# A change to a kernel

A Trainium2 kernel in Tile for eight cores. Each change is traced through the code before it is run; then its result is given, and at the end why.

## The inputs

From the reference program:

~~~python
kernel_name = 'mk_xattn_ffn_d1_seqx_r2_6088c4'
~~~

The reference program's inputs, by name, type and shape, before any split over the cores:

~~~text
x: bfloat16 [2, 2048, 512]
ctx_1024: bfloat16 [2, 128, 512]
mask_Bx1xSxS2_fk0: bfloat16 [2, 1, 2048, 128]
L0_xattn_wq_w: bfloat16 [512, 512]
L0_xattn_wq_b: bfloat16 [512]
L0_xattn_wk_w: bfloat16 [512, 512]
L0_xattn_wk_b: bfloat16 [512]
L0_xattn_wv_w: bfloat16 [512, 512]
L0_xattn_wv_b: bfloat16 [512]
L0_xattn_wo_w: bfloat16 [512, 512]
L0_xattn_wo_b: bfloat16 [512]
L0_ffn_w_freq_real: bfloat16 [512, 512]
L0_ffn_w_freq_imag: bfloat16 [512, 512]
L0_ffn_bias: bfloat16 [512]
~~~

## The kernel

This version passes the check below.

~~~python
import numpy as np
import concourse.bass as bass
import concourse.tile as tile
from concourse import mybir
from concourse.kernels.custom_comms.operand import get_peer_info
from concourse.libnrt import PhysicalAddress, logical_to_physical_core_id
from concourse.masks import make_identity
BF = mybir.dt.bfloat16
F32 = mybir.dt.float32
ACT = mybir.ActivationFunctionType
ALU = mybir.AluOpType
ENG = mybir.EngineType
D = 512
H = 16
HD = 32
ROWS = 512
KEYS = 128
N_CORES = 8
TINY = 1e-36
WARM = 8
LOAD = dict(
    x0=2800, x1=2800, wq=4400, cs=4800, x2=5600, x3=5600, bqk=5650, wk=7200, ms=7950, wv=9550,
    wr=11150, ft=11750, wi=13350, bo=13750, gt=15350, wo=16950, bf=17350,
)
EPS = 1e-5
def input_shard_spec():
    rows = ("core_b", "hbm")
    return {
        "x": ("core_a", rows, None),
        "ctx_1024": ("core_a", None, None),
        "mask_Bx1xSxS2_fk0": ("core_a", None, rows, None),
    }
def _bf16(a):
    import jax.numpy as jnp
    return np.asarray(jnp.asarray(a.astype(np.float32)).astype(jnp.bfloat16))
def _tables():
    k = np.arange(D)
    ang = 2.0 * np.pi * ((k[:, None] * k[None, :]) % D) / D
    C, S = np.cos(ang), np.sin(ang)
    f = np.zeros((4, 128, 2, 2, 192))
    g = np.zeros((2, 128, 4, 512))
    for nb in range(4):
        for par in range(2):
            n = slice(nb * 128 + par, nb * 128 + 128, 2)
            t = np.concatenate([S[:256, n], C[:256, n], -S[:256, n]], axis=1)
            f[nb, :, :, par] = t.reshape(2, 128, 192).transpose(1, 0, 2)
    for jh in range(2):
        j = slice(jh * 256, jh * 256 + 256)
        t = np.concatenate([C[:, j], -S[:, j]], axis=1) / D
        g[jh] = t.reshape(4, 128, 512).transpose(1, 0, 2)
    return _bf16(f), _bf16(g)
ORDER = [
    "ct", "st0", "st1", "rs0", "xh0", "rs1", "xt0", "xh1", "st2", "xe0:ACT", "xt1", "pb", "rs2",
    "pbe:ACT", "q0", "cte:DVE", "st3", "xh2", "xe1:ACT", "q0e:ACT", "k", "mt", "ke:DVE", "rs3",
    "xt2", "xh3", "mte:ACT", "s1", "s0", "e1", "q1", "xe2:DVE", "nz1", "e0", "xt3", "nz0",
    "q1e:ACT", "fr1", "pc1:Pool", "xe3:ACT", "fi0", "v", "ve:ACT", "s3", "pc0:Pool", "q3", "fr0",
    "pa0:Pool", "pa1:Pool", "e3", "nz3", "pb1:Pool", "s2", "fi1", "q3e:ACT", "e2", "q2", "pv1",
    "nz2", "pa3:Pool", "q2e:ACT", "pc3:DVE", "s5", "pb3:Pool", "u00", "xb1", "s4", "u10", "e5",
    "rc1", "pc2:DVE", "pv3", "pb2:Pool", "nz5", "rc3", "u01", "pb0:Pool", "nt1", "s7", "pa2:Pool",
    "e4", "nt3", "ue0:ACT", "pc5:Pool", "nz4", "pv2", "pb5:Pool", "e7", "rc2", "pc4:Pool", "pv0",
    "u11", "pa5:DVE", "rc0", "nt2", "ue1:ACT", "pa4:Pool", "nz7", "nt0", "s6", "a1", "e6", "pv5",
    "pb4:Pool", "m", "rc5", "pv4", "pb7:Pool", "nz6", "rc4", "ae1:ACT", "pc7:Pool", "me:ACT", "b1",
    "nt5", "nt4", "pa7:DVE", "a2", "pv7", "xb2", "ae2:ACT", "x11", "ga", "xb0", "rc7", "a0", "b2",
    "pa6:DVE", "xf1:DVE", "pb6:DVE", "nt7", "pc6:DVE", "ag", "ae0:ACT", "b0", "x12", "pv6", "x10",
    "xf0:Pool", "rc6", "nt6", "c2", "ce2:ACT", "c0", "a3", "ce0:ACT", "ae3:DVE", "c1", "mo2", "mo0",
    "xb3", "ce1:DVE", "b3", "nm0", "d0", "nm2", "mo1", "sq0", "x13", "l20", "c3", "r20", "xf2:Pool",
    "sq2", "xf3:Pool", "l22", "y0", "nm1", "d2", "sq1", "ce3:DVE", "mo3", "l21", "d1", "r22", "nm3",
    "y2", "sq3", "r21", "d3", "y1", "z0", "l23", "z1", "o0", "z2", "r23", "y3", "z3", "o3", "o1",
    "o2",
]
class Plan:
    def __init__(self):
        self.t = {}
    def add(self, name, eng, dur, deps=(), emit=None, at=0, take=None, give=(), alt=None):
        assert name not in self.t, name
        self.t[name] = dict(
            name=name, eng=eng, dur=dur, deps=list(deps), emit=emit, at=at, take=take,
            give=list(give), alt=alt,
        )
    def order(self):
        assert {e.split(":")[0] for e in ORDER} == set(self.t)
        return ORDER
def kernel(tc, ins, outs):
    nc = tc.nc
    x = ins["x"][:, :, :][0].rearrange("(t p) d -> p t d", p=128)
    ctx = ins["ctx_1024"][:, :, :][0]
    mask = ins["mask_Bx1xSxS2_fk0"][:, :, :, :][0, 0].rearrange("(t p) k -> p t k", p=128)
    out = outs[0][:, :, :].rearrange("b s d -> (b s) d")
    ftab_np, gtab_np = _tables()
    ftab = nc.inline_tensor(ftab_np, name="ftab")
    gtab = nc.inline_tensor(gtab_np, name="gtab")
    def wview(name):
        return ins[name][:, :].rearrange("(kb p) d -> p kb d", p=128)
    with (
        tc.tile_pool(name="const", bufs=1) as cp,
        tc.tile_pool(name="work", bufs=2) as wp,
        tc.tile_pool(name="small", bufs=4) as sp,
        tc.tile_pool(name="psc", bufs=2, space=bass.MemoryType.PSUM) as psc,
        tc.tile_pool(name="pctx", bufs=2, space=bass.MemoryType.PSUM) as pctx,
        tc.tile_pool(name="pgen", bufs=2, space=bass.MemoryType.PSUM) as pgen,
        tc.manual_schedule(
            engines={ENG.PE, ENG.Activation, ENG.DVE, ENG.Pool, ENG.SP}
        ),
    ):
        xs = cp.tile([128, 4, D], BF, name="xs")
        cs = cp.tile([128, D], BF, name="cs")
        bqk = cp.tile([8, 128], BF, name="bqk")
        wk = cp.tile([128, 4, D], BF, name="wk")
        wq = cp.tile([128, 4, D], BF, name="wq")
        ms = cp.tile([128, 4, KEYS], BF, name="ms")
        wv = cp.tile([128, 4, D], BF, name="wv")
        bv = cp.tile([1, D], BF, name="bv")
        wr = cp.tile([128, 4, D], BF, name="wr")
        wi = cp.tile([128, 4, D], BF, name="wi")
        bo = cp.tile([128, D], BF, name="bo")
        bf = cp.tile([128, D], BF, name="bf")
        ft = cp.tile([128, 2, 2, 192], BF, name="ft")
        gt = cp.tile([128, 4, 512], BF, name="gt")
        wo = cp.tile([128, 4, D], BF, name="wo")
        nc.sync.dma_start(xs[:, 0:2], x[:, 0:2])
        nc.scalar.dma_start(wq[:], wview("L0_xattn_wq_w"))
        nc.scalar.preload_act_table_set("natural_log_exp_and_others")
        nc.sync.dma_start(cs[:], ctx[:, :])
        nc.sync.dma_start(xs[:, 2:4], x[:, 2:4])
        nc.sync.dma_start(bqk[0:4, :], ins["L0_xattn_wq_b"][:].rearrange("(a b) -> a b", b=128))
        nc.sync.dma_start(bqk[4:8, :], ins["L0_xattn_wk_b"][:].rearrange("(a b) -> a b", b=128))
        nc.sync.dma_start(wk[:], wview("L0_xattn_wk_w"))
        nc.sync.dma_start(ms[:], mask)
        nc.sync.dma_start(bv[:], ins["L0_xattn_wv_b"][:].rearrange("(a b) -> a b", a=1))
        nc.sync.dma_start(wv[:], wview("L0_xattn_wv_w"))
        def load_freq(t, name):
            w = wview(name)
            nc.gpsimd.memset(t[0:1, 0], 0.0)
            nc.sync.dma_start(t[1:128, 0], w[1:128, 0])
            nc.sync.dma_start(t[:, 1:4], w[:, 1:4])
        load_freq(wr, "L0_ffn_w_freq_real")
        pid = nc.sync.partition_id()
        nc.sync.dma_start(
            ft[:], ftab[:, :, :, :, :][bass.ds(pid // 2, 1)].rearrange("a p k r n -> (a p) k r n")
        )
        load_freq(wi, "L0_ffn_w_freq_imag")
        nc.sync.dma_start(bo[:], ins["L0_xattn_wo_b"][:].partition_broadcast(128))
        nc.sync.dma_start(
            gt[:], gtab[:, :, :, :][bass.ds(pid % 2, 1)].rearrange("a p k n -> (a p) k n")
        )
        nc.sync.dma_start(wo[:], wview("L0_xattn_wo_w"))
        nc.sync.dma_start(bf[:], ins["L0_ffn_bias"][:].partition_broadcast(128))
        tiny = cp.tile([128, 128], BF, name="tiny")
        nc.vector.memset(tiny[:], TINY)
        epst = cp.tile([128, 1], F32, name="epst")
        nc.vector.memset(epst[:], EPS)
        mean_w = cp.tile([128, 1], BF, name="mean_w")
        nc.vector.memset(mean_w[:], -1.0 / D)
        one = cp.tile([1, 128], BF, name="one")
        nc.vector.memset(one[:], 1.0)
        va = cp.tile([128, H, HD + 1], BF, name="va")
        nc.vector.memset(va[:], 1.0)
        ident = cp.tile([128, 128], BF, name="ident")
        make_identity(nc, ident[:])
        def keep_warm(n):
            w = psc.tile([128, 512], F32, name="warm", tag="sps")
            for _ in range(n):
                nc.tensor.matmul(
                    w[:], tiny[:], va[:].rearrange("p h d -> p (h d)")[:, 0:512],
                    start=True, stop=True,
                )
        def transposes(src, pool=pgen, tag="gen"):
            pt = pool.tile([128, len(src), 128], BF, name="pt", tag=tag)
            for i, s in enumerate(src):
                nc.tensor.transpose(pt[:, i], s, ident[:])
            return pt
        def blocks(ap):
            return [ap[:, i * 128 : (i + 1) * 128] for i in range(4)]
        def phys(logical):
            return PhysicalAddress.from_phys(logical_to_physical_core_id(logical))
        def engines(src, dst):
            return bin(get_peer_info(src, dst).peer_dma_mask).count("1")
        def sb(name, shape, dtype=BF):
            return cp.tile(shape, dtype, name=name)
        bT = sb("bT", [128, 8], F32)
        cT = sb("cT", [128, 4, KEYS])
        xh = sb("xh", [128, 4, D])
        xT = sb("xT", [128, 4, ROWS])
        qT = sb("qT", [128, 4, ROWS])
        kT = sb("kT", [128, 4, KEYS])
        mT = sb("mT", [128, 4, 128])
        xb = sb("xb", [128, 4, D], F32)
        ctl = sb("ctl", [128, 4, D])
        x1 = sb("x1", [128, 4, D])
        x1b = sb("x1b", [128, 4, D], F32)
        ys = sb("ys", [128, 4, D])
        sdr = sb("sdr", [128, 2, 2, D])
        sdi = sb("sdi", [128, 2, 2, D])
        uT = sb("uT", [128, 4, 256])
        msl = sb("msl", [128, 256])
        mall = sb("mall", [128, N_CORES, 256])
        rx = sb("rx", [128, 4, N_CORES - 1, D])
        P = Plan()
        ps, tl = {}, {}
        def small(name):
            tl[name] = sp.tile([128, 1], F32, name=name, tag=name.rstrip("0123456789"))
            return tl[name]
        def copy_out(dst, src):
            def emit(eng):
                if eng == "ACT":
                    nc.scalar.copy(dst(), src())
                else:
                    nc.vector.tensor_copy(dst(), src())
            return emit
        def evac(name, src, dst, dep=None, act=478, dve=331, view=lambda ap: ap, first="ACT"):
            d = {"ACT": act, "DVE": dve}
            P.add(
                name, first, d[first], [dep or src],
                copy_out(dst, lambda: view(ps[src][:])), give=[src], alt=d,
            )
        def transpose_piece(name, src, pool=pgen, tag="gen"):
            def emit():
                ps[name] = transposes(src(), pool, tag)
            return emit
        P.add("ct", "PE", 430, emit=transpose_piece("ct", lambda: blocks(cs)), at=LOAD["cs"], take="gen")
        evac("cte", "ct", lambda: cT[:])
        def emit():
            ps["pb"] = pctx.tile([128, 8], BF, name="pb", tag="cps")
            nc.tensor.transpose(ps["pb"][:], bqk[:], ident[0:8, 0:8])
        P.add("pb", "PE", 60, emit=emit, at=LOAD["bqk"], take="cps")
        evac("pbe", "pb", lambda: bT[:], act=58, dve=70)
        def emit():
            ps["k"] = pgen.tile([128, 4, KEYS], F32, name="kps", tag="gen")
            for d in range(4):
                for k in range(4):
                    nc.tensor.matmul(
                        ps["k"][:, d], wk[:, k, d * 128 : (d + 1) * 128], cT[:, k],
                        start=(k == 0), stop=(k == 3),
                    )
        P.add("k", "PE", 986, ["cte"], emit, at=LOAD["wk"], take="gen")
        def add_bias(dst, src, b0, n, width):
            nc.vector.tensor_tensor(
                dst, src, bT[:, b0 : b0 + n].unsqueeze(2).broadcast_to([128, n, width]), ALU.add
            )
        def bias_evac(name, src, dst, b0, n, width, first):
            def emit(eng):
                if eng == "DVE":
                    add_bias(dst, ps[src][:], b0, n, width)
                else:
                    for i in range(n):
                        nc.scalar.activation(
                            dst[:, i], ps[src][:, i], ACT.Identity, bias=bT[:, b0 + i : b0 + i + 1]
                        )
            d = {"DVE": 602, "ACT": n * (144 + int(width * 0.833))}
            P.add(name, first, d[first], [src, "pbe"], emit, give=[src], alt=d)
        bias_evac("ke", "k", kT[:], 4, 4, KEYS, "DVE")
        def emit():
            ps["v"] = pgen.tile([128, D], F32, name="vps", tag="gen")
            for k in range(4):
                nc.tensor.matmul(ps["v"][:], cT[:, k], wv[:, k], start=(k == 0), stop=False)
            nc.tensor.matmul(ps["v"][:], one[:], bv[:], start=False, stop=True)
        P.add("v", "PE", 1310, ["cte"], emit, at=LOAD["wv"], take="gen")
        evac(
            "ve", "v", lambda: va[:, :, 0:HD], dve=602,
            view=lambda ap: ap.rearrange("p (h d) -> p h d", h=H),
        )
        P.add(
            "mt", "PE", 264, emit=transpose_piece("mt", lambda: [ms[:, t] for t in range(4)], pctx, "cps"),
            at=LOAD["ms"], take="cps",
        )
        evac("mte", "mt", lambda: mT[:])
        for t in range(4):
            def emit(t=t):
                st = sp.tile([128, 6], F32, name="st", tag="st")
                nc.vector.bn_stats(st[:], xs[:, t])
                tl["mv", t] = sp.tile([128, 2], F32, name="mv", tag="mv")
                nc.vector.bn_aggr(tl["mv", t][:], st[:])
            P.add(f"st{t}", "DVE", 810, emit=emit, at=LOAD[f"x{t}"])
            def emit(t=t):
                nc.scalar.activation(small(f"lnx{t}")[:], tl["mv", t][:, 1:2], ACT.Ln, bias=epst[:])
                nc.scalar.activation(small(f"rsx{t}")[:], tl[f"lnx{t}"][:], ACT.Exp, scale=-0.5)
            P.add(f"rs{t}", "ACT", 430, [f"st{t}"], emit)
            def emit(t=t):
                nc.vector.tensor_scalar(
                    xh[:, t], xs[:, t], tl["mv", t][:, 0:1], tl[f"rsx{t}"][:], ALU.subtract, ALU.mult
                )
            P.add(f"xh{t}", "DVE", 323, [f"rs{t}"], emit)
            P.add(
                f"xt{t}", "PE", 264, [f"xh{t}"],
                transpose_piece(f"xt{t}", lambda t=t: blocks(xh[:, t]), pctx, "cps"), take="cps",
            )
            evac(f"xe{t}", f"xt{t}", lambda t=t: xT[:, :, t * 128 : (t + 1) * 128])
        def q_piece(name, r0, n, blks):
            def emit():
                ps[name] = pgen.tile([128, len(blks), n], F32, name="qps", tag="gen")
                for i, db in enumerate(blks):
                    for k in range(4):
                        nc.tensor.matmul(
                            ps[name][:, i], wq[:, k, db * 128 : (db + 1) * 128], xT[:, k, r0 : r0 + n],
                            start=(k == 0), stop=(k == 3),
                        )
            P.add(
                name, "PE", 1050, [f"xe{t}" for t in range(r0 // 128, (r0 + n) // 128)], emit,
                at=LOAD["wq"], take="gen",
            )
        q_piece("q0", 0, 128, range(4))
        bias_evac("q0e", "q0", qT[:, :, 0:128], 0, 4, 128, "DVE")
        q_piece("q1", 128, 128, range(4))
        bias_evac("q1e", "q1", qT[:, :, 128:256], 0, 4, 128, "DVE")
        q_piece("q2", 256, 256, range(0, 2))
        bias_evac("q2e", "q2", qT[:, 0:2, 256:512], 0, 2, 256, "ACT")
        q_piece("q3", 256, 256, range(2, 4))
        bias_evac("q3e", "q3", qT[:, 2:4, 256:512], 2, 2, 256, "ACT")
        for t in range(4):
            P.add(
                f"xb{t}", "Pool", 1105, [], at=LOAD["bo"],
                emit=lambda t=t: nc.gpsimd.tensor_tensor(xb[:, t], xs[:, t], bo[:], ALU.add),
            )
        for nm, w, sd in (("r", wr, sdr), ("i", wi, sdi)):
            for par, op in enumerate((ALU.add, ALU.subtract)):
                P.add(
                    f"f{nm}{par}", "DVE", 602, [], at=LOAD["w" + nm],
                    emit=lambda w=w, sd=sd, par=par, op=op: nc.vector.tensor_tensor(
                        sd[:, par], w[:, 0:2], w[:, 2:4], op
                    ),
                )
        for op in range(2):
            for o in range(2):
                def emit(op=op, o=o):
                    if o == 0:
                        ps[f"u{op}0"] = pgen.tile([128, 2, 2, 64, 2], F32, name="ups", tag="gen")
                    c = op * 2 + o
                    ob = slice(c * 128, (c + 1) * 128)
                    for par in range(2):
                        dst = ps[f"u{op}0"][:, o, :, :, par]
                        for k in range(2):
                            nc.tensor.matmul(
                                dst, sdr[:, par, k, ob], ft[:, k, par, 64:192],
                                start=(k == 0), stop=False,
                            )
                        for k in range(2):
                            nc.tensor.matmul(
                                dst, sdi[:, par, k, ob], ft[:, k, par, 0:128],
                                start=False, stop=(k == 1),
                            )
                deps = ["fr0", "fr1", "fi0", "fi1"] if o == 0 else [f"u{op}0"]
                P.add(
                    f"u{op}{o}", "PE", 470, deps, emit, at=LOAD["ft"], take="gen" if o == 0 else None
                )
            evac(
                f"ue{op}", f"u{op}0", lambda op=op: uT[:, op * 2 : op * 2 + 2], dep=f"u{op}1", dve=602,
                view=lambda ap: ap.rearrange("p o c n r -> p o (c n r)"),
            )
        def emit():
            ps["m"] = pgen.tile([128, 256], F32, name="mps", tag="gen")
            for o in range(4):
                nc.tensor.matmul(ps["m"][:], uT[:, o, 0:128], gt[:, o, 0:256], start=(o == 0), stop=False)
                nc.tensor.matmul(ps["m"][:], uT[:, o, 128:256], gt[:, o, 256:512], start=False, stop=(o == 3))
        P.add("m", "PE", 1048, ["ue0", "ue1"], emit, at=LOAD["gt"], take="gen")
        evac("me", "m", lambda: msl[:], act=264, dve=335)
        cc_of = []
        def emit():
            cc = cc_of[0]
            for arm in tc.SwitchCoreId([ENG.Pool], n=128):
                rank = arm.logical % N_CORES
                base = arm.logical - rank
                nrecv = 0
                for off in range(1, N_CORES):
                    to = phys(base + (rank + off) % N_CORES)
                    peer = get_peer_info(arm.pa, to)
                    cc.remote_dma(
                        mall[:, rank], msl[:], remote_sem=cc.sems[0],
                        pid=peer.peer_pid, routing_id=peer.peer_routing_id,
                        dma_engine_mask=peer.peer_dma_mask, local_sem=cc.sems[5],
                    )
                    nrecv += engines(to, arm.pa)
                nc.gpsimd.tensor_copy(mall[:, rank], msl[:])
                cc.wait_inc(cc.sems[0], nrecv, acquire=[mall[:]])
        P.add("ga", "Pool", 1000, ["me"], emit)
        P.add("ag", "AG", 3500, ["ga"])
        for i in range(8):
            t, gp = divmod(i, 2)
            def emit(i=i, t=t, gp=gp):
                ps[f"s{i}"] = psc.tile([128, 2, 4, 128], F32, name="sps", tag="sps")
                for blk in range(4):
                    for g in range(2):
                        pr = slice((gp * 2 + g) * 32, (gp * 2 + g) * 32 + 32)
                        nc.tensor.matmul(
                            ps[f"s{i}"][:, g, blk], kT[pr, blk], qT[pr, blk, t * 128 : (t + 1) * 128],
                            start=True, stop=True,
                        )
            q = {0: ["q0e"], 1: ["q1e"], 2: ["q2e", "q3e"], 3: ["q2e", "q3e"]}[t]
            P.add(f"s{i}", "PE", 373, ["ke"] + q, emit, take="sps")
            def emit(i=i):
                tl[f"e{i}"] = wp.tile([128, 8, 128], BF, name="e", tag="e", bufs=8)
                nc.scalar.activation(
                    tl[f"e{i}"][:], ps[f"s{i}"][:].rearrange("p g b r -> p (g b) r"),
                    ACT.Exp, scale=float(HD) ** -0.5,
                )
            P.add(f"e{i}", "ACT", 904, [f"s{i}"], emit)
            def emit(i=i, t=t):
                tl[f"nz{i}"] = wp.tile([128, 8, 128], BF, name="nz", tag="nz", bufs=8)
                nc.vector.scalar_tensor_tensor(
                    tl[f"nz{i}"][:], ps[f"s{i}"][:].rearrange("p g b r -> p (g b) r"), 0.0,
                    mT[:, t].unsqueeze(1).broadcast_to([128, 8, 128]),
                    ALU.not_equal, ALU.mult,
                )
                tl[f"p{i}"] = wp.tile([128, 8, 128], BF, name="p", tag="p", bufs=8)
            P.add(f"nz{i}", "DVE", 1135, [f"e{i}", "mte"], emit, give=[f"s{i}"])
            for nm, a, b, first in (("pa", 0, 2, "DVE"), ("pb", 2, 4, "Pool"), ("pc", 4, 8, "Pool")):
                def emit(eng, i=i, a=a, b=b):
                    e = nc.vector if eng == "DVE" else nc.gpsimd
                    e.tensor_tensor(
                        tl[f"p{i}"][:, a:b], tl[f"e{i}"][:, a:b], tl[f"nz{i}"][:, a:b], ALU.mult
                    )
                d = {"DVE": 67 + (b - a) * 67, "Pool": 60 + (b - a) * 262}
                P.add(f"{nm}{i}", first, d[first], [f"nz{i}"], emit, alt=d)
            def emit(i=i, gp=gp):
                cps = ps[f"pv{i}"] = pctx.tile([128, 4, 2, HD + 1], F32, name="cps", tag="cps")
                vg = va[:].rearrange("p (b r) d -> p b r d", r=4)[:, :, gp * 2 : gp * 2 + 2]
                nc.tensor.matmul(cps[:], tiny[:], vg, start=True, stop=False, skip_group_check=True)
                for g in range(2):
                    for blk in range(4):
                        nc.tensor.matmul(
                            cps[:, blk, g], tl[f"p{i}"][:, g * 4 + blk], vg[:, blk, g],
                            start=False, stop=(g == 1 and blk == 3), skip_group_check=True,
                        )
            P.add(f"pv{i}", "PE", 436, [f"pa{i}", f"pb{i}", f"pc{i}", "ve"], emit, take="cps")
            def emit(i=i):
                tl[f"rc{i}"] = sp.tile([128, 4, 2], F32, name="rc", tag="rc")
                nc.vector.reciprocal(tl[f"rc{i}"][:], ps[f"pv{i}"][:, :, :, HD])
            P.add(f"rc{i}", "DVE", 115, [f"pv{i}"], emit)
            def emit(i=i, t=t, gp=gp):
                nc.vector.tensor_tensor(
                    ctl[:, t].rearrange("p (b r d) -> p b r d", b=4, r=4)[:, :, gp * 2 : gp * 2 + 2],
                    ps[f"pv{i}"][:, :, :, 0:HD],
                    tl[f"rc{i}"][:].unsqueeze(3).broadcast_to([128, 4, 2, HD]),
                    ALU.mult,
                )
            P.add(f"nt{i}", "DVE", 335, [f"rc{i}"], emit, give=[f"pv{i}"])
        def send(t):
            cc = cc_of[0]
            for arm in tc.SwitchCoreId([ENG.Pool, ENG.SP], n=128):
                rank = arm.logical % N_CORES
                base = arm.logical - rank
                root = phys(base)
                if t == 0:
                    nsent = sum(
                        engines(arm.pa, phys(base + (rank + off) % N_CORES))
                        for off in range(1, N_CORES)
                    )
                    cc.wait_inc(
                        cc.sems[5], nsent, acquire_for_writing=[msl[:]], block_collective=True
                    )
                if rank:
                    peer = get_peer_info(arm.pa, root)
                    cc.remote_dma(
                        rx[:, t, rank - 1], ys[:, t], remote_sem=cc.sems[1 + t],
                        pid=peer.peer_pid, routing_id=peer.peer_routing_id,
                        dma_engine_mask=peer.peer_dma_mask,
                    )
                else:
                    total = sum(engines(phys(base + r_), root) for r_ in range(1, N_CORES))
                    cc.wait_inc(cc.sems[1 + t], total, acquire=[rx[:, t]])
                    ov = out.rearrange("(c t p) d -> t p c d", t=4, p=128)
                    nc.sync.dma_start(ov[t][:, 0], ys[:, t])
                    nc.sync.dma_start(ov[t][:, 1:8], rx[:, t])
        for t in range(4):
            P.add(
                f"a{t}", "PE", 264, [f"nt{2 * t}", f"nt{2 * t + 1}"],
                transpose_piece(f"a{t}", lambda t=t: blocks(ctl[:, t])), take="gen",
            )
            tl[f"ae{t}"] = cp.tile([128, 4, 128], BF, name=f"cTt{t}")
            evac(f"ae{t}", f"a{t}", lambda t=t: tl[f"ae{t}"][:])
            def emit(t=t):
                ps[f"b{t}"] = pgen.tile([128, D], F32, name="ops", tag="gen")
                for k in range(4):
                    nc.tensor.matmul(
                        ps[f"b{t}"][:], tl[f"ae{t}"][:, k], wo[:, k], start=(k == 0), stop=(k == 3)
                    )
            P.add(f"b{t}", "PE", 1052, [f"ae{t}"], emit, at=LOAD["wo"], take="gen")
            P.add(
                f"x1{t}", "DVE", 602, [f"b{t}", f"xb{t}"],
                lambda t=t: nc.vector.tensor_tensor(x1[:, t], ps[f"b{t}"][:], xb[:, t], ALU.add),
                give=[f"b{t}"],
            )
            P.add(
                f"xf{t}", "Pool", 1105, [f"x1{t}"],
                lambda eng, t=t: (nc.vector if eng == "DVE" else nc.gpsimd).tensor_tensor(
                    x1b[:, t], x1[:, t], bf[:], ALU.add
                ),
                at=LOAD["bf"], alt={"Pool": 1105, "DVE": 602},
            )
            P.add(
                f"c{t}", "PE", 264, [f"x1{t}"],
                transpose_piece(f"c{t}", lambda t=t: blocks(x1[:, t])), take="gen",
            )
            tl[f"ce{t}"] = cp.tile([128, 4, 128], BF, name=f"x1T{t}")
            evac(f"ce{t}", f"c{t}", lambda t=t: tl[f"ce{t}"][:])
            def emit(t=t):
                ps[f"mo{t}"] = pctx.tile([128, 1], F32, name="nmean_ps", tag="cps")
                for k in range(4):
                    nc.tensor.matmul(
                        ps[f"mo{t}"][:], tl[f"ce{t}"][:, k], mean_w[:], start=(k == 0), stop=(k == 3)
                    )
            P.add(f"mo{t}", "PE", 76, [f"ce{t}"], emit, take="cps")
            P.add(
                f"nm{t}", "ACT", 52, [f"mo{t}"],
                lambda t=t: nc.scalar.copy(small(f"nmean{t}")[:], ps[f"mo{t}"][:]), give=[f"mo{t}"],
            )
            def emit(t=t):
                junk = wp.tile([128, D], BF, name="junk")
                nc.scalar.activation(
                    junk[:], x1[:, t], ACT.Square, bias=tl[f"nmean{t}"][:],
                    accum_out=small(f"ssd{t}")[:],
                )
            P.add(f"sq{t}", "ACT", 740, [f"nm{t}"], emit)
            P.add(
                f"l2{t}", "ACT", 188, [f"sq{t}"],
                lambda t=t: nc.scalar.activation(
                    small(f"lny{t}")[:], tl[f"ssd{t}"][:], ACT.Ln, bias=epst[:], scale=1.0 / D
                ),
            )
            P.add(
                f"r2{t}", "ACT", 95, [f"l2{t}"],
                lambda t=t: nc.scalar.activation(
                    small(f"rsy{t}")[:], tl[f"lny{t}"][:], ACT.Exp, scale=-0.5
                ),
            )
            def emit(t=t):
                ps[f"d{t}"] = pgen.tile([128, D], F32, name="yps", tag="gen")
                for k in range(4):
                    nc.tensor.matmul(
                        ps[f"d{t}"][:], tl[f"ce{t}"][:, k],
                        mall[:, 2 * k : 2 * k + 2].rearrange("p a f -> p (a f)"),
                        start=(k == 0), stop=(k == 3),
                    )
            P.add(f"d{t}", "PE", 1052, [f"ce{t}", "ag"], emit, take="gen")
            P.add(
                f"y{t}", "DVE", 663, [f"d{t}", f"r2{t}", f"xf{t}"],
                lambda t=t: nc.vector.scalar_tensor_tensor(
                    ys[:, t], ps[f"d{t}"][:], tl[f"rsy{t}"][:], x1b[:, t], ALU.mult, ALU.add
                ),
                give=[f"d{t}"],
            )
            P.add(
                f"z{t}", "Pool", 350, [f"y{t}"] + ([f"z{t - 1}"] if t else []),
                lambda t=t: send(t),
            )
            P.add(f"o{t}", "OUT", 2900, [f"z{t}"])
        keep_warm(WARM)
        with tc.collective(
            replica_groups=[list(range(N_CORES))], shared_outs=[mall[:], rx[:]], sems=6
        ) as cc:
            cc_of.append(cc)
            for entry in P.order():
                name, _, eng = entry.partition(":")
                piece = P.t[name]
                if piece["alt"]:
                    piece["emit"](eng or piece["eng"])
                elif piece["emit"]:
                    piece["emit"]()
~~~

## The check

Each version is built for the chip and then run in the instruction-level simulator with its race detector on. The run must end, and the outputs must be finite and agree with the reference within bounds. A version can fail by a data race, a semaphore race, a deadlock, NaN or inf, wrong values, a read of memory that it has not written, or a refusal by the build. The simulator fills memory that was never written with NaN and refuses most reads of bytes that still belong to an earlier tile. Tile gives a tile its slot at its first write; tiles of one tag take their slots in the order in which the code first writes them, while other ready work may be reordered; a deadlock over slots is found when the kernel is built.

## Change 1, to the kernel above

~~~diff
--- before.py
+++ after.py
@@ -17,11 +17,19 @@
 KEYS = 128
 N_CORES = 8
 TINY = 1e-36
+SAFE = 60.0
 WARM = 8
-LOAD = dict(
-    x0=2800, x1=2800, wq=4400, cs=4800, x2=5600, x3=5600, bqk=5650, wk=7200, ms=7950, wv=9550,
-    wr=11150, ft=11750, wi=13350, bo=13750, gt=15350, wo=16950, bf=17350,
+LOADS = (
+    ("x01", 2048), ("wq", 4096), ("cs", 1024), ("x23", 2048), ("bqk", 256), ("wk", 4096),
+    ("ms", 1024), ("wr", 4096), ("ft", 1536), ("wi", 4096), ("wv", 4096), ("gt", 4096), ("bo", 1024),
+    ("wo", 4096), ("bf", 1024),
 )
+LOAD = {}
+_bytes = 0
+for _name, _size in LOADS:
+    _bytes += _size * 128
+    LOAD[_name] = 2000 + _bytes // 360
+LOAD.update(x0=LOAD["x01"], x1=LOAD["x01"], x2=LOAD["x23"], x3=LOAD["x23"])
 EPS = 1e-5
 def input_shard_spec():
     rows = ("core_b", "hbm")
@@ -50,23 +58,24 @@
         g[jh] = t.reshape(4, 128, 512).transpose(1, 0, 2)
     return _bf16(f), _bf16(g)
 ORDER = [
-    "ct", "st0", "st1", "rs0", "xh0", "rs1", "xt0", "xh1", "st2", "xe0:ACT", "xt1", "pb", "rs2",
-    "pbe:ACT", "q0", "cte:DVE", "st3", "xh2", "xe1:ACT", "q0e:ACT", "k", "mt", "ke:DVE", "rs3",
-    "xt2", "xh3", "mte:ACT", "s1", "s0", "e1", "q1", "xe2:DVE", "nz1", "e0", "xt3", "nz0",
-    "q1e:ACT", "fr1", "pc1:Pool", "xe3:ACT", "fi0", "v", "ve:ACT", "s3", "pc0:Pool", "q3", "fr0",
-    "pa0:Pool", "pa1:Pool", "e3", "nz3", "pb1:Pool", "s2", "fi1", "q3e:ACT", "e2", "q2", "pv1",
-    "nz2", "pa3:Pool", "q2e:ACT", "pc3:DVE", "s5", "pb3:Pool", "u00", "xb1", "s4", "u10", "e5",
-    "rc1", "pc2:DVE", "pv3", "pb2:Pool", "nz5", "rc3", "u01", "pb0:Pool", "nt1", "s7", "pa2:Pool",
-    "e4", "nt3", "ue0:ACT", "pc5:Pool", "nz4", "pv2", "pb5:Pool", "e7", "rc2", "pc4:Pool", "pv0",
-    "u11", "pa5:DVE", "rc0", "nt2", "ue1:ACT", "pa4:Pool", "nz7", "nt0", "s6", "a1", "e6", "pv5",
-    "pb4:Pool", "m", "rc5", "pv4", "pb7:Pool", "nz6", "rc4", "ae1:ACT", "pc7:Pool", "me:ACT", "b1",
-    "nt5", "nt4", "pa7:DVE", "a2", "pv7", "xb2", "ae2:ACT", "x11", "ga", "xb0", "rc7", "a0", "b2",
-    "pa6:DVE", "xf1:DVE", "pb6:DVE", "nt7", "pc6:DVE", "ag", "ae0:ACT", "b0", "x12", "pv6", "x10",
-    "xf0:Pool", "rc6", "nt6", "c2", "ce2:ACT", "c0", "a3", "ce0:ACT", "ae3:DVE", "c1", "mo2", "mo0",
-    "xb3", "ce1:DVE", "b3", "nm0", "d0", "nm2", "mo1", "sq0", "x13", "l20", "c3", "r20", "xf2:Pool",
-    "sq2", "xf3:Pool", "l22", "y0", "nm1", "d2", "sq1", "ce3:DVE", "mo3", "l21", "d1", "r22", "nm3",
-    "y2", "sq3", "r21", "d3", "y1", "z0", "l23", "z1", "o0", "z2", "r23", "y3", "z3", "o3", "o1",
-    "o2",
+    "st1", "st0", "rs1", "rs0", "xh1", "xt1", "xh0", "st3", "ct", "xt0", "xe1:ACT", "st2",
+    "cte:ACT", "rs3", "pb", "pbe:ACT", "q1", "q1e:DVE", "k", "xh3", "xe0:ACT", "rs2", "mt", "q0",
+    "xh2", "mte:DVE", "fr0", "xt3", "ke:ACT", "xt2", "kq:ACT", "s2", "xe3:DVE", "xe2:DVE", "s3",
+    "q2", "e2", "q0e:DVE", "e3", "q3", "qq1:Pool", "q2e:ACT", "fi0", "nz2", "mb", "qq0:Pool",
+    "pb2:Pool", "nz3", "q3e:ACT", "qq2:ACT", "fi1", "s4", "fr1", "pc2:Pool", "e4", "pa2:DVE", "s7",
+    "pc3:Pool", "nz4", "e7", "v", "s0", "xb1", "ve:ACT", "nz7", "qq3:ACT", "pv2", "rc2", "u00",
+    "pa4:Pool", "e0", "pb7:DVE", "pa3:Pool", "nt2", "nz0", "s6", "pc7:Pool", "e6", "u01", "pa7:DVE",
+    "qn", "nz6", "qnm", "pb3:Pool", "ue0:ACT", "s5", "pv3", "kn", "rc3", "pv7", "knm", "rc7",
+    "pb0:Pool", "s1", "pa0:Pool", "pc4:Pool", "u10", "e5", "nt3", "nt7", "e1", "u11", "pc0:Pool",
+    "ue1:ACT", "bd", "fl", "nz5", "fle", "nz1", "pb6:Pool", "pv0", "m", "pb4:Pool", "rc0",
+    "pc5:DVE", "pa5:Pool", "a1", "pa6:Pool", "pv4", "nt0", "pb5:Pool", "if", "pv5", "rc4",
+    "pc6:Pool", "ae1:ACT", "me:ACT", "rc5", "nt4", "pa1:Pool", "pb1:Pool", "b1", "pv6", "nt5", "a2",
+    "pc1:DVE", "pv1", "x11", "ae2:DVE", "rc6", "ga", "c1", "rc1", "b2", "nt1", "ce1:ACT", "xb2",
+    "a0", "xb3", "nt6", "xb0", "mo1", "ag", "x12", "nm1", "a3", "ae0:ACT", "ae3:ACT", "sq1", "l21",
+    "b0", "x10", "b3", "x13", "r21", "d1", "c0", "xf1:Pool", "ce0:ACT", "mo0", "nm0", "y1", "z1",
+    "c3", "sq0", "ce3:DVE", "l20", "r20", "d0", "mo3", "i1", "xf0:DVE", "y0", "c2", "xf3:DVE",
+    "nm3", "z0", "ce2:ACT", "mo2", "i0", "d3", "xf2:DVE", "sq3", "l23", "nm2", "r23", "o1", "y3",
+    "o0", "sq2", "z3", "d2", "l22", "i3", "r22", "o3", "y2", "z2", "i2", "o2",
 ]
 class Plan:
     def __init__(self):
@@ -95,6 +104,7 @@
         tc.tile_pool(name="const", bufs=1) as cp,
         tc.tile_pool(name="work", bufs=2) as wp,
         tc.tile_pool(name="small", bufs=4) as sp,
+        tc.tile_pool(name="redo", bufs=1) as rp,
         tc.tile_pool(name="psc", bufs=2, space=bass.MemoryType.PSUM) as psc,
         tc.tile_pool(name="pctx", bufs=2, space=bass.MemoryType.PSUM) as pctx,
         tc.tile_pool(name="pgen", bufs=2, space=bass.MemoryType.PSUM) as pgen,
@@ -120,31 +130,46 @@
         nc.sync.dma_start(xs[:, 0:2], x[:, 0:2])
         nc.scalar.dma_start(wq[:], wview("L0_xattn_wq_w"))
         nc.scalar.preload_act_table_set("natural_log_exp_and_others")
-        nc.sync.dma_start(cs[:], ctx[:, :])
-        nc.sync.dma_start(xs[:, 2:4], x[:, 2:4])
-        nc.sync.dma_start(bqk[0:4, :], ins["L0_xattn_wq_b"][:].rearrange("(a b) -> a b", b=128))
-        nc.sync.dma_start(bqk[4:8, :], ins["L0_xattn_wk_b"][:].rearrange("(a b) -> a b", b=128))
-        nc.sync.dma_start(wk[:], wview("L0_xattn_wk_w"))
-        nc.sync.dma_start(ms[:], mask)
-        nc.sync.dma_start(bv[:], ins["L0_xattn_wv_b"][:].rearrange("(a b) -> a b", a=1))
-        nc.sync.dma_start(wv[:], wview("L0_xattn_wv_w"))
         def load_freq(t, name):
             w = wview(name)
             nc.gpsimd.memset(t[0:1, 0], 0.0)
             nc.sync.dma_start(t[1:128, 0], w[1:128, 0])
             nc.sync.dma_start(t[:, 1:4], w[:, 1:4])
-        load_freq(wr, "L0_ffn_w_freq_real")
-        pid = nc.sync.partition_id()
-        nc.sync.dma_start(
-            ft[:], ftab[:, :, :, :, :][bass.ds(pid // 2, 1)].rearrange("a p k r n -> (a p) k r n")
-        )
-        load_freq(wi, "L0_ffn_w_freq_imag")
-        nc.sync.dma_start(bo[:], ins["L0_xattn_wo_b"][:].partition_broadcast(128))
-        nc.sync.dma_start(
-            gt[:], gtab[:, :, :, :][bass.ds(pid % 2, 1)].rearrange("a p k n -> (a p) k n")
-        )
-        nc.sync.dma_start(wo[:], wview("L0_xattn_wo_w"))
-        nc.sync.dma_start(bf[:], ins["L0_ffn_bias"][:].partition_broadcast(128))
+        pid = []
+        def load(name):
+            if name == "cs":
+                nc.sync.dma_start(cs[:], ctx[:, :])
+            elif name == "x23":
+                nc.sync.dma_start(xs[:, 2:4], x[:, 2:4])
+            elif name == "bqk":
+                nc.sync.dma_start(bqk[0:4, :], ins["L0_xattn_wq_b"][:].rearrange("(a b) -> a b", b=128))
+                nc.sync.dma_start(bqk[4:8, :], ins["L0_xattn_wk_b"][:].rearrange("(a b) -> a b", b=128))
+            elif name == "wk":
+                nc.sync.dma_start(wk[:], wview("L0_xattn_wk_w"))
+            elif name == "ms":
+                nc.sync.dma_start(ms[:], mask)
+            elif name == "wv":
+                nc.sync.dma_start(bv[:], ins["L0_xattn_wv_b"][:].rearrange("(a b) -> a b", a=1))
+                nc.sync.dma_start(wv[:], wview("L0_xattn_wv_w"))
+            elif name == "wr":
+                load_freq(wr, "L0_ffn_w_freq_real")
+                pid.append(nc.sync.partition_id())
+            elif name == "wi":
+                load_freq(wi, "L0_ffn_w_freq_imag")
+            elif name == "ft":
+                tab = ftab[:, :, :, :, :][bass.ds(pid[0] // 2, 1)]
+                nc.sync.dma_start(ft[:], tab.rearrange("a p k r n -> (a p) k r n"))
+            elif name == "gt":
+                tab = gtab[:, :, :, :][bass.ds(pid[0] % 2, 1)]
+                nc.sync.dma_start(gt[:], tab.rearrange("a p k n -> (a p) k n"))
+            elif name == "bo":
+                nc.sync.dma_start(bo[:], ins["L0_xattn_wo_b"][:].partition_broadcast(128))
+            elif name == "bf":
+                nc.sync.dma_start(bf[:], ins["L0_ffn_bias"][:].partition_broadcast(128))
+            elif name == "wo":
+                nc.sync.dma_start(wo[:], wview("L0_xattn_wo_w"))
+        for name, _ in LOADS:
+            load(name)
         tiny = cp.tile([128, 128], BF, name="tiny")
         nc.vector.memset(tiny[:], TINY)
         epst = cp.tile([128, 1], F32, name="epst")
@@ -155,6 +180,12 @@
         nc.vector.memset(one[:], 1.0)
         va = cp.tile([128, H, HD + 1], BF, name="va")
         nc.vector.memset(va[:], 1.0)
+        heads = cp.tile([128, 64], BF, name="heads")
+        nc.gpsimd.memset(heads[:], 0.0)
+        for g in range(4):
+            nc.gpsimd.memset(heads[g * 32 : g * 32 + 32, g:64:20], 1.0)
+        ones = cp.tile([128, 128], BF, name="ones")
+        nc.vector.memset(ones[:], 1.0)
         ident = cp.tile([128, 128], BF, name="ident")
         make_identity(nc, ident[:])
         def keep_warm(n):
@@ -193,6 +224,13 @@
         sdi = sb("sdi", [128, 2, 2, D])
         uT = sb("uT", [128, 4, 256])
         msl = sb("msl", [128, 256])
+        qq = sb("qq", [128, 4, ROWS])
+        kk = sb("kk", [128, 4, KEYS])
+        mb = sb("mb", [128, 4, KEYS])
+        peak = sb("peak", [16, 4], F32)
+        bad16 = sb("bad16", [16, 1])
+        flag = sb("flag", [1, 2], F32)
+        flag_i = sb("flag_i", [1, 1], mybir.dt.int32)
         mall = sb("mall", [128, N_CORES, 256])
         rx = sb("rx", [128, 4, N_CORES - 1, D])
         P = Plan()
@@ -207,10 +245,10 @@
                 else:
                     nc.vector.tensor_copy(dst(), src())
             return emit
-        def evac(name, src, dst, dep=None, act=478, dve=331, view=lambda ap: ap, first="ACT"):
+        def evac(name, src, dst, dep=None, act=478, dve=331, view=lambda ap: ap, first="ACT", also=()):
             d = {"ACT": act, "DVE": dve}
             P.add(
-                name, first, d[first], [dep or src],
+                name, first, d[first], [dep or src, *also],
                 copy_out(dst, lambda: view(ps[src][:])), give=[src], alt=d,
             )
         def transpose_piece(name, src, pool=pgen, tag="gen"):
@@ -373,6 +411,119 @@
                 cc.wait_inc(cc.sems[0], nrecv, acquire=[mall[:]])
         P.add("ga", "Pool", 1000, ["me"], emit)
         P.add("ag", "AG", 3500, ["ga"])
+        def square(name, src, dst, dep, n):
+            def emit(eng):
+                if eng == "ACT":
+                    nc.scalar.activation(dst(), src(), ACT.Square)
+                else:
+                    e = nc.vector if eng == "DVE" else nc.gpsimd
+                    e.tensor_tensor(dst(), src(), src(), ALU.mult)
+            P.add(name, "Pool", 1105, [dep], emit, alt={"Pool": 1105, "ACT": 569, "DVE": 335})
+        square("kq", lambda: kT[:], lambda: kk[:], "ke", 512)
+        square("qq0", lambda: qT[:, :, 0:128], lambda: qq[:, :, 0:128], "q0e", 512)
+        square("qq1", lambda: qT[:, :, 128:256], lambda: qq[:, :, 128:256], "q1e", 512)
+        square("qq2", lambda: qT[:, 0:2, 256:512], lambda: qq[:, 0:2, 256:512], "q2e", 512)
+        square("qq3", lambda: qT[:, 2:4, 256:512], lambda: qq[:, 2:4, 256:512], "q3e", 512)
+        def norms(name, src, n, deps, dur, col):
+            def emit():
+                ps[name] = pgen.tile([16, n], F32, name="nps", tag="gen")
+                for k in range(4):
+                    nc.tensor.matmul(
+                        ps[name][:], heads[:, k * 16 : k * 16 + 16], src[:, k],
+                        start=(k == 0), stop=(k == 3),
+                    )
+            P.add(name, "PE", dur, deps, emit, take="gen")
+            def emit():
+                nc.vector.tensor_reduce(
+                    peak[:, col : col + 1], ps[name][:], mybir.AxisListType.X, ALU.max
+                )
+            P.add(name + "m", "DVE", 70 + int(n * 1.04), [name], emit, give=[name])
+        norms("kn", kk, KEYS, ["kq"], 230, 0)
+        norms("qn", qq, ROWS, [f"qq{i}" for i in range(4)], 870, 1)
+        P.add(
+            "mb", "DVE", 602, [], at=LOAD["ms"],
+            emit=lambda: nc.vector.scalar_tensor_tensor(
+                mb[:], ms[:], 0.0, ms[:], ALU.not_equal, ALU.not_equal
+            ),
+        )
+        def emit():
+            nc.vector.tensor_tensor(peak[:, 2:3], peak[:, 0:1], peak[:, 1:2], ALU.mult)
+            nc.vector.tensor_scalar(
+                bad16[:], peak[:, 2:3], float(SAFE * SAFE * HD), 0.0, ALU.is_le, ALU.is_equal
+            )
+        P.add("bd", "DVE", 250, ["knm", "qnm"], emit)
+        def emit():
+            ps["fl"] = pctx.tile([1, 128], F32, name="fps", tag="cps")
+            for t in range(4):
+                nc.tensor.matmul(ps["fl"][:], ones[:, 0:1], mb[:, t], start=(t == 0), stop=False)
+            nc.tensor.matmul(ps["fl"][:], bad16[:], ones[0:16], start=False, stop=True)
+        P.add("fl", "PE", 300, ["bd", "mb"], emit, take="cps")
+        def emit():
+            nc.vector.tensor_reduce(flag[:, 0:1], ps["fl"][:], mybir.AxisListType.X, ALU.max)
+            nc.vector.tensor_scalar(flag_i[:], flag[:, 0:1], 0.0, None, ALU.is_gt)
+        P.add("fle", "DVE", 330, ["fl"], emit, give=["fl"])
+        bad = []
+        def redo():
+            for i in range(8):
+                t, gp = divmod(i, 2)
+                s_ps = psc.tile([128, 8, 128], F32, name="redo_s", tag="sps")
+                for blk in range(4):
+                    for g in range(2):
+                        pr = slice((gp * 2 + g) * 32, (gp * 2 + g) * 32 + 32)
+                        nc.tensor.matmul(
+                            s_ps[:, g * 4 + blk], qT[pr, blk, t * 128 : (t + 1) * 128], kT[pr, blk],
+                            start=True, stop=True,
+                        )
+                sm = rp.tile([128, 8, 128], F32, name="sm")
+                nc.vector.scalar_tensor_tensor(
+                    sm[:], s_ps[:], float(HD) ** -0.5,
+                    ms[:, t].unsqueeze(1).broadcast_to([128, 8, 128]), ALU.mult, ALU.mult,
+                )
+                zs = rp.tile([128, 8, 128], F32, name="zs")
+                nc.vector.tensor_scalar(zs[:], sm[:], 0.0, -1e9, ALU.is_equal, ALU.mult)
+                nc.vector.tensor_tensor(sm[:], sm[:], zs[:], ALU.add)
+                r = rp.tile([128, 3, 8], F32, name="r")
+                nc.vector.tensor_reduce(r[:, 0], sm[:], mybir.AxisListType.X, ALU.max)
+                nc.vector.tensor_tensor(
+                    sm[:], sm[:], r[:, 0].unsqueeze(2).broadcast_to([128, 8, 128]), ALU.subtract
+                )
+                nc.scalar.activation(sm[:], sm[:], ACT.Exp)
+                nc.vector.tensor_reduce(r[:, 1], sm[:], mybir.AxisListType.X, ALU.add)
+                nc.vector.reciprocal(r[:, 2], r[:, 1])
+                pn = rp.tile([128, 8, 128], BF, name="pn")
+                nc.vector.tensor_tensor(
+                    pn[:], sm[:], r[:, 2].unsqueeze(2).broadcast_to([128, 8, 128]), ALU.mult
+                )
+                p_ps = psc.tile([128, 8, 128], BF, name="redo_p", tag="sps")
+                for j in range(8):
+                    nc.tensor.transpose(p_ps[:, j], pn[:, j], ident[:])
+                pt = rp.tile([128, 8, 128], BF, name="pt")
+                nc.scalar.copy(pt[:], p_ps[:])
+                c_ps = psc.tile([128, 4, 2, HD], F32, name="redo_c", tag="sps")
+                for blk in range(4):
+                    for g in range(2):
+                        nc.tensor.matmul(
+                            c_ps[:, blk, g], pt[:, g * 4 + blk], va[:, blk * 4 + gp * 2 + g, 0:HD],
+                            start=True, stop=True,
+                        )
+                if gp == 0:
+                    cn = rp.tile([128, D], BF, name="cn")
+                nc.scalar.copy(
+                    cn[:].rearrange("p (b r d) -> p b r d", b=4, r=4)[:, :, gp * 2 : gp * 2 + 2], c_ps[:]
+                )
+                if gp == 1:
+                    nc.scalar.copy(tl[f"ae{t}"][:, 0], transposes(blocks(cn), psc, "sps")[:])
+        def emit():
+            v = nc.values_load(
+                flag_i[0:1, 0:1], engines=[ENG.PE, ENG.Activation, ENG.DVE], min_val=0, max_val=1,
+                skip_runtime_bounds_check_because="the flag is the result of a comparison",
+            )
+            bad.append(v)
+            with tc.If(v != 0):
+                redo()
+        P.add(
+            "if", "IF", 800, ["fle", "q0e", "q1e", "q2e", "q3e", "ke", "ve"], emit, take="sps", give=["if"]
+        )
         for i in range(8):
             t, gp = divmod(i, 2)
             def emit(i=i, t=t, gp=gp):
@@ -400,7 +551,7 @@
                     mT[:, t].unsqueeze(1).broadcast_to([128, 8, 128]),
                     ALU.not_equal, ALU.mult,
                 )
-                tl[f"p{i}"] = wp.tile([128, 8, 128], BF, name="p", tag="p", bufs=8)
+                tl[f"p{i}"] = tl[f"nz{i}"]
             P.add(f"nz{i}", "DVE", 1135, [f"e{i}", "mte"], emit, give=[f"s{i}"])
             for nm, a, b, first in (("pa", 0, 2, "DVE"), ("pb", 2, 4, "Pool"), ("pc", 4, 8, "Pool")):
                 def emit(eng, i=i, a=a, b=b):
@@ -433,26 +584,20 @@
                     ALU.mult,
                 )
             P.add(f"nt{i}", "DVE", 335, [f"rc{i}"], emit, give=[f"pv{i}"])
+        order = []
         def send(t):
             cc = cc_of[0]
+            order.append(t)
             for arm in tc.SwitchCoreId([ENG.Pool, ENG.SP], n=128):
                 rank = arm.logical % N_CORES
                 base = arm.logical - rank
                 root = phys(base)
-                if t == 0:
-                    nsent = sum(
-                        engines(arm.pa, phys(base + (rank + off) % N_CORES))
-                        for off in range(1, N_CORES)
-                    )
-                    cc.wait_inc(
-                        cc.sems[5], nsent, acquire_for_writing=[msl[:]], block_collective=True
-                    )
                 if rank:
                     peer = get_peer_info(arm.pa, root)
                     cc.remote_dma(
                         rx[:, t, rank - 1], ys[:, t], remote_sem=cc.sems[1 + t],
                         pid=peer.peer_pid, routing_id=peer.peer_routing_id,
-                        dma_engine_mask=peer.peer_dma_mask,
+                        dma_engine_mask=peer.peer_dma_mask, local_sem=cc.sems[5],
                     )
                 else:
                     total = sum(engines(phys(base + r_), root) for r_ in range(1, N_CORES))
@@ -460,18 +605,31 @@
                     ov = out.rearrange("(c t p) d -> t p c d", t=4, p=128)
                     nc.sync.dma_start(ov[t][:, 0], ys[:, t])
                     nc.sync.dma_start(ov[t][:, 1:8], rx[:, t])
+                if len(order) == 4:
+                    n = sum(
+                        engines(arm.pa, phys(base + (rank + off) % N_CORES)) for off in range(1, N_CORES)
+                    )
+                    if rank:
+                        n += 4 * engines(arm.pa, root)
+                    cc.wait_inc(
+                        cc.sems[5], n, acquire_for_writing=[msl[:], ys[:]], block_collective=True
+                    )
         for t in range(4):
             P.add(
                 f"a{t}", "PE", 264, [f"nt{2 * t}", f"nt{2 * t + 1}"],
                 transpose_piece(f"a{t}", lambda t=t: blocks(ctl[:, t])), take="gen",
             )
-            tl[f"ae{t}"] = cp.tile([128, 4, 128], BF, name=f"cTt{t}")
-            evac(f"ae{t}", f"a{t}", lambda t=t: tl[f"ae{t}"][:])
+            tl[f"ae{t}"] = cp.tile([128, 2, 4, 128], BF, name=f"cTt{t}")
+            evac(
+                f"ae{t}", f"a{t}",
+                lambda t=t: tl[f"ae{t}"][:, bass.ds(bad[0], 1)].rearrange("p a b k -> p (a b) k"),
+                also=["if"],
+            )
             def emit(t=t):
                 ps[f"b{t}"] = pgen.tile([128, D], F32, name="ops", tag="gen")
                 for k in range(4):
                     nc.tensor.matmul(
-                        ps[f"b{t}"][:], tl[f"ae{t}"][:, k], wo[:, k], start=(k == 0), stop=(k == 3)
+                        ps[f"b{t}"][:], tl[f"ae{t}"][:, 0, k], wo[:, k], start=(k == 0), stop=(k == 3)
                     )
             P.add(f"b{t}", "PE", 1052, [f"ae{t}"], emit, at=LOAD["wo"], take="gen")
             P.add(
@@ -539,10 +697,10 @@
                 give=[f"d{t}"],
             )
             P.add(
-                f"z{t}", "Pool", 350, [f"y{t}"] + ([f"z{t - 1}"] if t else []),
-                lambda t=t: send(t),
-            )
-            P.add(f"o{t}", "OUT", 2900, [f"z{t}"])
+                f"z{t}", "Pool", 350, [f"y{t}"], lambda t=t: send(t),
+            )
+            P.add(f"i{t}", "IN", 2420, [f"z{t}"])
+            P.add(f"o{t}", "OUT", 2900, [f"i{t}"])
         keep_warm(WARM)
         with tc.collective(
             replica_groups=[list(range(N_CORES))], shared_outs=[mall[:], rx[:]], sems=6
~~~

### Trace

1. The diff, in order.
   - `SAFE`, the bound that bd tests; `LOADS`, the order of the loads; `LOAD`: estimated times only.
   - `ORDER`: new emission order, with new names kq, qq0-3, kn, knm, qn, qnm, mb, bd, fl, fle, if, i0-3.
   - Pool `rp`, bufs=1. The loads become `load(name)`, and wv moves after wi.
   - Constants `heads` [128,64], `ones`; buffers qq, kk, mb, peak, bad16, flag, flag_i.
   - `evac` gains `also`. Squares, norms, a flag, `redo` under `tc.If`.
   - `p{i}` aliases `nz{i}`.
   - `send`: the wait on sems[5] moves to the fourth call, and the ys sends count on sems[5].
   - `ae{t}` becomes [128,2,4,128] with a register-chosen half.

2. Do the loads still feed every reader? `pid.append(nc.sync.partition_id())` runs under "wr". LOADS has wr, ft, wi, wv, gt in that order, so `pid[0]` exists for ft and gt. All fifteen names but two have a branch, and x01 and wq are issued above. Every `LOAD[...]` key used below exists.

3. Does `ORDER` name exactly the pieces? Each family was counted: pa 2,4,3,7,0,5,6,1; pb 2,7,3,0,6,4,5,1; pc 2,3,7,4,0,5,6,1; pv, rc, nt, e, nz, s eight each; z, i, o four each. The new names each appear once. The assertion holds.

4. Does any third tile of a tag come before a release? Tag sps: s2, s3; nz2, nz3; s4, s7; nz4 then s0; nz7, nz0 then s6; nz6 then s5, s1; nz5, nz1; then "if". Two are live at most.
   Tag cps: xt1, xt0, xe1, pb; pbe, xe0, mt; mte, xt3, xt2; xe3, xe2, pv2, nt2, pv3, pv7, nt3, nt7, fl, fle, pv0, pv4, nt0, pv5, nt4, pv6, nt5, pv1, nt1, nt6, mo1, nm1, mo0, nm0, mo3, nm3, mo2. Two at most.
   Tag gen: ct; cte, q1 and k (q1e between), q0, ke, q2, q0e, q3; v; u00, qn; qnm, ue0, kn; u10, m; a1; ae1, me, b1, a2; x11, ae2, c1, b2; ce1, a0; x12, a3; then pairs to d2, each after its evacuation. No cycle over slots. PSUM stays 4+2+2 banks.

5. Space. Inputs take about 38.75 KiB, constants 2.3, state with rx (28 KiB) 91.5, ae 8, ce 4, work 34 (p's 16 KiB are gone), rp 13.1: about 192 KiB. The Trainium skill puts usable SBUF near 208 KiB per partition.

6. Heads mask. `heads[g * 32 : g * 32 + 32, g:64:20]` sets columns g, g+20, g+40, g+60; block k takes columns 16k..16k+15, so row 4k+g. The last, g=3, is column 63, inside 64. Output [16,512] fp32 is 2048 bytes, one bank. `tensor_reduce` writes fp32 `peak`, columns 0 and 1, before bd reads them; column 3 is never read.

7. The flag. mb is `(ms != 0) != ms`, zero for a binary mask. bad16 is `is_le` then `is_equal` 0, so 1 when the bound breaks. fl: four matmuls [128,1] by [128,128], then [16,1] by [16,128], into [1,128], start only at t=0. fle writes flag_i as 0 or 1. All six inputs have writers earlier in `ORDER` (kq, qq0-3 before qn, kn; mb before fl).

8. In-place product. pa, pb, pc write `tl[p{i}][:, a:b]`, the bytes of nz, each reading the same slice; 0:2, 2:4, 4:8 are disjoint. Could the rest of nz be consumed half-multiplied? pv is the only reader and comes after all three in the order for each i, pv2 after pb2, pc2, pa2, pv1 last after pc1. Tile tracks these read-after-write pairs.

9. The branch. It uses PE, ACT and DVE only; `values_load` names those three. Does redo's s_ps put two row tiles in one bank? Index `g * 4 + blk` at 512 bytes: g=0 fills bank 0, g=1 bank 1, so the row tiles for the two g stay apart, as the skill's row-tile rule needs. p_ps is 2 KiB, c_ps 1 KiB. They rotate two slots, each read before reuse. sm, zs, pn, pt, cn are written before reading; cn is made at gp=0 and finished at gp=1. Head index `blk * 4 + gp * 2 + g` agrees with the ctl layout. How `tc.If` is lowered under the manual schedule is not shown.

10. ae halves. With v=0, the evacuation writes half 0 and b reads `[:, 0, k]`. With v=1, redo writes half 0 and the evacuation half 1. So half 0 is always written, half 1 never read. `bad[0]` exists because "if" precedes ae1 in `ORDER`; the ae entries run on ACT and DVE, both holding the register. Either way the result is a valid softmax.

11. Semaphore 5. Broadcast adds engines(arm, peer) per peer, seven peers; each non-root adds 4 × engines(arm, root). The sole wait comes with `len(order) == 4`, that is in z2, after z1, z0, z3. It asks for exactly that total, and for the root only the seven. Can early increments satisfy it? No, the total needs all of them, and nothing clears or waits in between. `order.append(t)` is outside the arm loop, so all arms agree.
   The removed wait guarded msl before reuse; nothing writes msl after me, so no access is left exposed. ys[:, t] is written once each, by y{t}, ahead of z{t}.

12. Cross-core waits. The root blks Pool in z1 for peers' row 1. After z1, xf0, xf3, xf2 run on DVE and Pool holds only sends, so no work is starved. ga waits for peers' msl; me on every core depends on nothing from mall. Pool then runs xb2, xb3, xb0 after ga, and d needs x1 and mall only. sems[1+t] has its own index per t, so the order 1, 0, 3, 2 does not matter. No cycle appears.

13. Weighing. No fault was found. The riskiest new access is the register-chosen write `tl[f"ae{t}"][:, bass.ds(bad[0], 1)]` against redo's write and b's read of half 0; `also=["if"]` and the position of "if" before ae1 close it on the printed lines. The remaining doubt is the build's treatment of the runtime branch and of the final `acquire_for_writing` with ys. The forecast is a pass.

Verdict before the run: it passes the check (chance of passing: 72 in 100).

### Result

The version passed the check.

## Why change 1 passed

A near version deadlocked:

~~~text
concourse.bass_interp.DeadlockException: Deadlock detected!
Tile redo_p_682 (needed by I-659, BassTileConditionalBlock from kernel.py::522) is waiting for a slot of tag 'gen' of pool 'pgen' (bufs=2); all of that tag's slots are held by mps_622, pt_636.
If the tiles on a line above must be live at the same time, raise bufs= for their tag or give some of them another tag.
Core 0, ins I-1033, InstMatmult from kernel.py::567 deadlocked waiting for instruction I-659, BassTileConditionalBlock from kernel.py::522 to start in instruction I-1033
[cut]
~~~

From that version to this one:

~~~diff
--- before.py
+++ after.py
@@ -495,10 +495,10 @@
                     pn[:], sm[:], r[:, 2].unsqueeze(2).broadcast_to([128, 8, 128]), ALU.mult
                 )
-                p_ps = pgen.tile([128, 8, 128], BF, name="redo_p", tag="gen")
+                p_ps = psc.tile([128, 8, 128], BF, name="redo_p", tag="sps")
                 for j in range(8):
                     nc.tensor.transpose(p_ps[:, j], pn[:, j], ident[:])
                 pt = rp.tile([128, 8, 128], BF, name="pt")
                 nc.scalar.copy(pt[:], p_ps[:])
-                c_ps = pgen.tile([128, 4, 2, HD], F32, name="redo_c", tag="gen")
+                c_ps = psc.tile([128, 4, 2, HD], F32, name="redo_c", tag="sps")
                 for blk in range(4):
                     for g in range(2):
@@ -513,5 +513,5 @@
                 )
                 if gp == 1:
-                    nc.scalar.copy(tl[f"ae{t}"][:, 0], transposes(blocks(cn))[:])
+                    nc.scalar.copy(tl[f"ae{t}"][:, 0], transposes(blocks(cn), psc, "sps")[:])
         def emit():
             v = nc.values_load(
~~~

The likeliest place to break is the slots at `"if"`. A conditional block is scheduled as one unit, so all PSUM tiles inside `redo` must get slots while it stands between its neighbours in `ORDER`.

There, `"m"` and `"a1"` have both been written to tag `gen` (`bufs=2`), while their readers `"ae1:ACT"` and `"me:ACT"` come after `"if"`. `ae1` also cannot be emitted ahead, since its destination uses `bad[0]`, which the piece `"if"` appends.

The near version took `redo_p`, `redo_c` and the transposes of `cn` from `gen`. Its message names this: `redo_p_682`, needed by block I-659, waits while `mps_622` (piece `m`) and `pt_636` (by the order, `a1`) hold both slots. The block waits for slots that only instructions after it free.

Here all of `redo`'s PSUM tiles use `tag="sps"`. The last two users, `s5` and `s1`, have their final reads in `nz5` and `nz1`, both before `"if"`. So both slots can come free, and each `redo` tile is read before the slot is needed two tiles later. The rule comes from the message; the positions come from the code. Whether the run entered the branch is not shown.

On a chip. No chip run of this version is shown, and a pass in the simulator leaves that open.

The trace in hindsight. Step 4 decided it: it shows sps drained by "nz5, nz1; then "if"", and its gen list has m and a1 held with me and ae1 later. It did not place "if" in that gen list, so the reason for keeping `redo` out of `gen` went unsaid. Step 9 lists s_ps, p_ps and c_ps and omits the fourth sps tile, the transposes of `cn`.

Step 12 is false: "The root blks Pool in z1 for peers' row 1". That `wait_inc` has no `block_collective=True`, so it executes nothing and holds no engine; this core's later reads and writes of `rx[:, t]` wait. Its "ga waits for peers' msl" is false in the same way: the wait declared in `ga` holds later reads and writes of `mall`, such as those in `d{t}`. Step 13 is wrong to credit `also=["if"]`: it only adds to `deps`, which the printed emission loop never reads, so the position of `"if"` in `ORDER` does that work alone.

The pass settles, for the simulator, step 13's doubts over the build's handling of the runtime branch and of `acquire_for_writing` with ys.

To carry over. When a conditional block allocates pool tiles, list at its place in the emission order which slots of each tag it allocates from are still held, and check that every holder's last reader comes before the block, or that `bufs` leaves enough free slots for the block's tiles.
